# A change to a kernel

A Trainium2 kernel in raw Bass. Each change is traced through the code before it is run; then its result is given, and at the end why.

## The inputs

The reference program's inputs, by name, type and shape:

~~~text
x: float32 [16, 256, 256]
ctx_1024: float32 [16, 256, 256]
mask_BxS2_bk1: bool [16, 256]
L0_attn_A: float32 [64, 64]
L0_attn_Bm: float32 [256, 64]
L0_attn_W_imp: float32 [256, 64]
L0_attn_W_router: float32 [64, 256]
L0_attn_compress: float32 [64, 256, 128]
L0_attn_K: float32 [8192, 128]
L0_attn_V: float32 [8192, 256]
L0_xattn_Wq: float32 [256, 1024]
L0_xattn_Wkv: float32 [256, 2048]
L0_xattn_Wo: float32 [1024, 256]
L0_xattn_bo: float32 [256]
L0_ffn_controller: float32 [256, 32, 4]
L0_ffn_f1: float32 [256, 32, 4, 32]
L0_ffn_bias: float32 [32, 4, 32]
L0_ffn_f2: float32 [32, 4, 32, 256]
~~~

## The kernel

This version passes the check below. Parts that the changes do not touch are left out, as marked.

~~~python
from contextlib import ExitStack
import numpy as np
import concourse.bass as bass
from concourse import mybir
F32 = mybir.dt.float32
F32R = mybir.dt.float32r
U32 = mybir.dt.uint32
U8 = mybir.dt.uint8
ALU = mybir.AluOpType
ACT = mybir.ActivationFunctionType
AX = mybir.AxisListType.X
P = 128
B, S, D = 16, 256, 256
KT = D // P
TT = S // P
SD = 64
NC = 64
R = 128
NK = 8192
TOPK = 8
KW = 1024
H, DH = 16, 64
INNER = H * DH
NP = H // 2
# ... lines 25 to 27 left out
NG = B * S // GT
NT = B * S // P
NQ = SLOTS // 4
RAD = 16
EPS = 1e-5
K_SCALE = float(R) ** -0.5
# ... lines 34 to 40 stand in the diff
CH = 2048
NCH = NK // CH
PER = CH // CB
SCORES = NK // CB
# ... lines 45 to 49 left out
def turn_jobs(c):
# ... lines 51 to 56 left out
    if cross:
        jobs += [("Q", c, j) for j in range(4)]
    if prep:
        jobs += [("q", c + 2, 0)]
    if cross:
        jobs += [("PV", c, j) for j in range(NP // 2)]
# ... lines 63 to 69 left out
JOB = {key: n for n, key in enumerate(key for c in range(-3, B + 1) for key in turn_jobs(c))}
def build(nc, x, xT, xTs, ctxT, mcol, A, AT, BmT, WimpT, WrT, comp, KmT, V, Wq, Wk, Wv, Wo, bo, ctrl, f1, fb, f2,
          ident, eye2, spread, tie, cidx, out):
    rsc = nc.dram_tensor("den_scratch", [4, 2, 4, S], F32, kind="Internal").ap()
    scd = nc.dram_tensor("shared_compress", [B * KT, P * R], F32, kind="Internal").ap()
    x2d = nc.dram_tensor("x2_scratch", [B * S, D], F32, kind="Internal").ap()
    with ExitStack() as ctx:
        names = {}
        def sem(name):
            if name not in names:
                names[name] = ctx.enter_context(nc.semaphore(name))
            return names[name]
        def sb(stack, name, shape, dt=F32):
            return stack.enter_context(nc.sbuf_tensor(name, shape, dt))
        def ps(name, cols):
            return ctx.enter_context(nc.psum_tensor(name, [P, cols], F32))
        big = ps("score_bank", 4 * CB)
        side = ps("side_bank", 4 * CB)
        simb = side[:, 0:2 * CB]
        scp = [big[:, 0:2 * CB], big[:, 2 * CB:4 * CB]]
        sp_ = [simb[:, 0:CB], simb[:, CB:2 * CB]]
# ... lines 91 to 93 left out
        pp = [side[:, (2 + i) * CB:(3 + i) * CB] for i in range(2)]
        scb = [scp[0][:, 0:CB], scp[0][:, CB:2 * CB], scp[1][:, 0:CB]]
        den = scp[1][:, CB:CB + S]
        idn = sb(ctx, "identity", [P, P])
        neghalf = sb(ctx, "neghalf", [P, 2])
        main = ctx.enter_context(ExitStack())
        kh = sb(main, "keysT_hi", [P, NK], F32R)
        raw = main.enter_context(ExitStack())
        kraw = sb(raw, "keysT_raw", [P, NK])
        wraw = sb(raw, "comp_then_wqkv_raw", [P, 2, 3, KT, INNER])
        raw.close()
        kl = sb(main, "keysT_lo", [P, NK], F32R)
        wh, wl = sb(main, "wqkv_hi", [P, 3, KT, INNER], F32R), sb(main, "wqkv_lo", [P, 3, KT, INNER], F32R)
        wo = sb(main, "wo", [P, NP, D])
# ... lines 108 to 112 left out
        xt = sb(main, "xT_in", [P, KT, S])
# ... lines 114 to 116 left out
        pw = sb(pre, "A_pow", [P, RAD + 1, SD])
        qw = sb(pre, "A16_pow", [P, RAD + 1, SD])
        tpw = [sb(pre, f"AT_pow{i}", [SD, 2 * SD]) for i in range(8)]
        bmt = sb(pre, "Bm_T", [P, P])
        wit = sb(pre, "Wimp_T", [SD, D])
        wrt = sb(pre, "Wrouter_T", [P, KT, NC])
        ba = sb(pre, "Bm_A_pow", [P, KT, RAD, SD])
        gt = sb(pre, "scan_partial", [P, B, RAD])
        ht = sb(pre, "h_final_T", [SD, B])
        hm = sb(pre, "h_proj_diag", [P, KT, B, 32])
        impe = sb(pre, "importance", [P, S])
        imx = sb(pre, "imp_small", [P, 4])
        rte = sb(pre, "router_exp", [P, NT, NC])
        rmx = sb(pre, "router_max", [P, NT])
        rsm = sb(pre, "router_sum", [P, NT])
        rrc = sb(pre, "router_recip", [P, NT])
        uwd = sb(pre, "token_weight_diag", [P, TT, B * B])
# ... lines 134 to 137 left out
        cst = sb(pre, "comp_stage", [P, CH])
        scs = xs[:, 0, :, :, :].rearrange("p h b s -> p (h b s)")
        xs_step = xs[:, :, :, :, :].rearrange("p k h b (i n) -> p k h i b n", n=RAD)
        comp_at = [wraw[:, g // 3, g % 3, :, :].rearrange("p k c -> p (k c)") for g in range(6)]
# ... lines 142 to 147 stand in the diff
        cv = sb(work, "cand_val", [P, TT, NCH * 8])
        ci = sb(work, "cand_idx", [P, TT, NCH * 8], U32)
        cf = sb(work, "cand_idx_f", [P, NCH * 8])
        v8 = sb(work, "top_val", [P, TT, TOPK])
        p8 = sb(work, "top_pos", [P, TOPK], U32)
        eq = sb(work, "pos_onehot", [P, TOPK, NCH * 8])
        i8 = sb(work, "top_idx", [P, TT, TOPK], U32)
        nb = sb(work, "neg_max", [P, TT])
        w8 = sb(work, "top_weight", [P, TT, TOPK])
        wsum = sb(work, "weight_sum", [P, TT, 2])
        vg = sb(work, "v_rows", [P, TOPK, D])
        acc = sb(work, "x_sum", [P, TT, D])
        st = sb(work, "ln_stats", [P, TT, 6])
        ag = sb(work, "ln_aggr", [P, TT, 2])
        ve = sb(work, "ln_var", [P, TT])
        rs = sb(work, "ln_rstd", [P, TT])
        st2 = sb(work, "ln2_stats", [P, TT, 6])
        ag2 = sb(work, "ln2_aggr", [P, TT, 2])
        ve2 = sb(work, "ln2_var", [P, TT])
        rs2 = sb(work, "ln2_rstd", [P, TT])
        x1 = [sb(work, f"x1_{i}", [P, TT, D]) for i in range(2)]
        x1h = sb(work, "x1T_hi", [P, KT, S], F32R)
        shared = work.enter_context(ExitStack())
        rden = sb(shared, "den_recip", [P, S])
        shared.close()
# ... lines 173 to 180 stand in the diff
        exl = ctx.enter_context(ExitStack())
        xall = sb(exl, "x2_all", [P, B, 2, D])
        pma = sb(exl, "permT_all", [P, B * S])
# ... lines 184 to 192 left out
        dtt = sb(exl, "dispatchedT", [P, NT, KT, SLOTS, 4])
# ... lines 194 to 202 left out
        rs3 = [sb(d3, f"rstd3_{u}", [P, 1]) for u in range(U)]
        d3.close()
# ... lines 205 to 210 stand in the diff
        x2_g = x2d.rearrange("(j t p) d -> p j t d", p=P, t=2)
        f2_t = f2.rearrange("(j i) p d -> j p i d", i=2)
        out_t = out.rearrange("(n p) d -> n p d", p=P)
        block = ctx.enter_context(nc.Block())
        def need(eng, name, v):
            if v > 0:
                eng.wait_ge(sem(name), v)
        def job_bank(key):
            return pp[JOB[key] % 2]
        def job_free(eng, key):
            need(eng, f"proj_free{JOB[key] % 2}", JOB[key] // 2)
# ... lines 222 to 245 left out
        rt_bank = [sp_[0], sp_[1], bank4[:, 0, :], bank4[:, 2, :]]
        tr_bank = [bank4[:, 1, :], bank4[:, 3, :], sp_[0], sp_[1]]
        WCHUNKS = [(w, n, k) for n, w in ((2, Wv), (1, Wk), (0, Wq)) for k in range(KT)]
        @block.sync
        def _(sp):
            sp.dma_start(pw[:, 1, :], A).then_inc(sem("A_in"), 16)
            sp.dma_start(tpw[0][:, :], AT).then_inc(sem("A_in"), 16)
            sp.dma_start(bmt[:, :], BmT).then_inc(sem("bmt_in"), 16)
# ... lines 254 to 273 stand in the diff
                if 0 <= m < B:
                    need(sp, "ctx_lo", m)
                    sp.dma_start(ct[:, :, :], ctxT[:, :, m * S:(m + 1) * S]).then_inc(sem("ct_in"), 16)
# ... lines 277 to 282 left out
                if 0 < a + 1 < B:
                    if a >= 0:
                        job_full(sp, ("q", a, 0))
                    sp.dma_start(xt[:, :, :], xT[:, :, (a + 1) * S:(a + 2) * S]).then_inc(sem("xt_in"), 16)
# ... lines 287 to 297 left out
                for h in range(2):
                    n = 2 * c + h
                    if 0 <= c < B and n < 2 * B - 1:
# ... lines 301 to 303 left out
                        need(sp, "sim_full", NP * c + 4 * h + 4)
                        for o in range(2):
                            sp.dma_start(kt[64 * o:64 * o + 64, 4 * h:4 * h + 4, :],
                                         rsc[n % 4, o].unsqueeze(0).to_broadcast([64, 4, S])).then_inc(sem(f"rb_in{h}"), 16)
# ... lines 308 to 310 left out
            for n in range(NT):
                need(sp, "out_done", n + 1)
                sp.dma_start(out_t[n], xall[:, n // 2, n % 2, :]).then_inc(sem(f"out_stored{n % 4}"), 16)
            for u in range(4):
                sp.wait_ge(sem(f"out_stored{u}"), 16 * NT // 4)
        @block.tensor
        def _(pe):
            def mm(o, l, r, start=True, stop=True):
                return nc.tensor.matmul(o, l, r, start=start, stop=stop, skip_group_check=True)
            def mm3(o, lh, ll, rh, rl, first, last):
# ... lines 321 to 329 stand in the diff
                    pe.wait_ge(sem("pow_evac"), r)
                src, n = (pw, 1 << r) if r < 4 else (qw, 1 << (r - 4))
                m = 7 if r == 7 else n
                last = mm(scp[r % 2][:, 0:m * SD], tpw[r][:, :],
                          src[0:SD, 1:1 + m, :].rearrange("p a b -> p (a b)"))
                if r < 7:
                    last = mm(scp[r % 2][0:SD, 512:512 + 2 * SD], src[0:SD, n, :], tpw[r][:, :])
                last.then_inc(sem("pow_pe"), 1)
            def bm_powers(hf):
                for k in range(KT):
                    r = slice(k * SD, (k + 1) * SD)
                    last = mm((sp_, pp)[hf][k][:, :], bmt[r, :], pw[r, 8 * hf:8 * hf + 8, :].rearrange("p a b -> p (a b)"))
                last.then_inc(sem("ba_pe"), 1)
            def router(n):
                h, b0 = n // 2, n % 2 * 8
                for k in range(KT):
                    for o in range(2):
                        last = mm(rt_bank[n][o * NC:(o + 1) * NC, :], wrt[:, k, :], xs[:, k, h, b0 + o:b0 + 8:2, :],
                                  start=(k == 0), stop=(k == KT - 1))
                last.then_inc(sem("router_pe"), 1)
            def router_transpose(n):
                pe.wait_ge(sem("router_evac"), n + 1)
                for i in range(4):
# ... lines 353 to 398 stand in the diff
                    for c in range(4):
# ... lines 400 to 417 stand in the diff
            pe.wait_ge(sem("pre_dve"), PRE_DVE["nd_done"])
            for g in range(NG_SC):
                pe.wait_ge(sem(f"comp_in{g}"), 16)
                if g >= 4:
                    pe.wait_ge(sem(("sc_act", "sc_dve")[g % 2]), (g - 4) // 2 + 1)
                for c in range(4):
# ... lines 424 to 432 stand in the diff
                n, batch, tile, r = score_block(c, e)
                if not 0 <= batch < B:
                    return
# ... lines 436 to 441 stand in the diff
            def project(key, weight, cols, rh, rl):
                job_free(pe, key)
                for o in range(2):
                    cs = slice(cols + o * P, cols + (o + 1) * P)
                    for k in range(KT):
                        last = mm3(job_bank(key)[:, o * S:(o + 1) * S], wh[:, weight, k, cs], wl[:, weight, k, cs],
                                   rh[:, k, :], rl[:, k, :], k == 0, k == KT - 1)
                last.then_inc(full(key), 1)
            def x1_transpose(batch, tile):
                need(pe, "x1_done", TT * batch + tile + 1)
                need(pe, "exp_done", H * batch + tile - 1)
                for k in range(KT):
                    last = nc.tensor.transpose(sp_[tile][:, k * P:(k + 1) * P],
                                               x1[batch % 2][:, tile, k * P:(k + 1) * P], idn[:, :])
                last.then_inc(sem("x1T_pe"), 1)
            def sims(c, p):
                if p % 2 == 0:
                    job_done(pe, ("K", c, p // 2))
                    job_done(pe, ("Q", c, p // 2))
                need(pe, "exp_done", H * c + 2 * p)
                for k in range(KT):
                    for o in range(2):
                        r = slice(64 * o, 64 * o + 64)
                        last = mm(sp_[o][:, k * S:(k + 1) * S], kt[r, p, k * P:(k + 1) * P], qt[r, p, :])
                last.then_inc(sem("sim_full"), 1)
            def values(c, j):
# ... lines 468 to 471 left out
                job_free(pe, key)
                for p in (2 * j, 2 * j + 1):
                    need(pe, "clip_done", H * c + 2 * p + 2)
                    for k in range(KT):
                        for o in range(2):
                            h = 2 * p + o
                            last = mm(job_bank(key)[64 * o:64 * o + 64, (p % 2) * S:(p % 2 + 1) * S],
# ... lines 479 to 481 left out
            def denominators(c, h):
                need(pe, "rden_done", 2 * c + h)
                for j in range(2):
                    for k in range(KT):
                        for q in range(4):
                            last = mm(den[32 * q:32 * q + 32, :], sel[:, j, :],
# ... lines 488 to 490 left out
            def shared_q(batch):
                key = ("q", batch, 0)
                need(pe, "xt_in", 16 * (batch + 1))
                need(pe, "sct_in", 16 * (batch + 1))
                job_free(pe, key)
                for k in range(KT):
                    last = mm(job_bank(key)[:, 0:S], sct[:, k, :], xt[:, k, :], k == 0, k == KT - 1)
                last.then_inc(full(key), 1)
            def x2_transpose(j):
# ... lines 500 to 502 left out
                for t in range(2):
                    for k in range(KT):
                        last = nc.tensor.transpose(scb[0][:, (2 * k + t) * P:(2 * k + t + 1) * P],
                                                   xall[:, j, t, k * P:(k + 1) * P], idn[:, :])
                last.then_inc(sem("x2T_pe"), 1)
            def logit(j, bank):
# ... lines 509 to 511 left out
                for k in range(KT):
                    last = mm(bank, ctr[:, k, :], xbt[j % 2][:, k, :, :].rearrange("p t s -> p (t s)"), k == 0, k == KT - 1)
# ... lines 514 to 520 left out
            def project_v(batch, j):
                key, tile, hf = ("V", batch, j), j // 2, j % 2
                job_free(pe, key)
                for k in range(KT):
                    tc, cs = slice(tile * P, (tile + 1) * P), slice(hf * 512, (hf + 1) * 512)
# ... lines 526 to 531 stand in the diff
                shared_q(1)
                for e in range(12, 20):
# ... lines 534 to 548 left out
                x1_transpose(0, 0)
                for e in range(4):
# ... lines 551 to 557 stand in the diff
                for e in range(4, 8):
                    score(0, e)
                project(("Q", 0, 2), 0, 4 * P, x1h, x1l)
                sims(0, 0)
                project(("Q", 0, 3), 0, 6 * P, x1h, x1l)
                for e in range(8, 12):
                    score(0, e)
            for c in TURNS:
# ... lines 566 to 580 left out
                for tile in range(TT):
                    if out and p < B - 1:
# ... lines 583 to 585 left out
                        job_free(pe, key)
                        for n in range(NP):
                            last = mm(job_bank(key)[:, 0:D], qt[:, n, tile * P:(tile + 1) * P], wo[:, n, :],
                                      start=(n == 0), stop=(n == NP - 1))
# ... lines 590 to 600 left out
                if cross:
                    need(pe, "x1_lo", TT * (c + 1))
# ... lines 603 to 687 left out
            def inter_transpose(n):
                need(pe, "inter_evac", n - 2)
                for g in range(4):
                    for k in range(KT):
                        c0 = g * D + k * P
                        last = nc.tensor.transpose(set2[n % 3][:, c0:c0 + P], dtt[:, n, k, :, g], idn[:, :])
                last.then_inc(sem("inter_pe"), 1)
            def collect(n):
                need(pe, "inter_evac", n + 1)
                need(pe, "sum3", n - 1)
                for g in range(4):
                    t0 = n * P + GT * g
                    last = mm(pp[n % 2][GT * g:GT * (g + 1), 0:D], pma[:, t0:t0 + GT], it_[n % NI][:, g, :])
                last.then_inc(sem("comb_pe"), 1)
# ... lines 702 to 722 left out
            for n in range(-1, NT):
# ... lines 724 to 735 left out
                if n + 2 < NT:
                    last = perm_transpose(n + 2)
                if n == XN:
                    need(pe, "x2_done", B)
                    for t in range(2):
                        for k in range(KT):
                            last = nc.tensor.transpose(set4[0][:, 1 + 2 * t, D + k * P:D + (k + 1) * P],
                                                       xall[:, B - 1, t, k * P:(k + 1) * P], idn[:, :])
                if n == XN + 3:
                    for k in range(KT):
                        last = mm(set4[1][:, 3, D:2 * D], ctr[:, k, :],
                                  xbt[(B - 1) % 2][:, k, :, :].rearrange("p t s -> p (t s)"), k == 0, k == KT - 1)
                last.then_inc(sem(f"disp_pe{n % 2}"), 1)
            pe.wait_ge(sem("disp_act"), NT + 2)
            pe.wait_ge(sem("disp_dve"), NT)
# ... lines 751 to 754 left out
                if j >= 0:
                    expert_out(j)
# ... lines 757 to 767 stand in the diff
                             (idn[:, :], ident)):
                act.dma_start(dst, src).then_inc(sem("small_in"), 16)
            def key_hi(n):
                act.wait_ge(sem(f"k_in{n}"), 16)
                nc.scalar.copy(kh[:, n * KW:(n + 1) * KW], kraw[:, n * KW:(n + 1) * KW]).then_inc(sem("k_hi"), 1)
            def router_exp(n):
                act.wait_ge(sem("router_sub"), n + 1)
                nc.scalar.activation(rte[:, 8 * n:8 * n + 8, :], rte[:, 8 * n:8 * n + 8, :], ACT.Exp)\
                    .then_inc(sem("router_exp"), 1)
# ... lines 777 to 789 stand in the diff
            for dst, src in ((bob[:, :], bo), (cix[:, :, :], cidx), (mcu[:, :, :], mcol)):
                act.dma_start(dst, src).then_inc(sem("main_const"), 16)
# ... lines 792 to 805 stand in the diff
                act.wait_ge(sem("sc_pe"), g + 1)
                nc.scalar.copy(scs[:, g * 512:(g + 1) * 512], bank4[:, g % 4, :]).then_inc(sem("sc_act"), 1)
# ... lines 808 to 816 left out
            def score_out(c, e):
# ... lines 818 to 824 left out
                nc.scalar.copy(srow[n // PER % 2][:, i * CB:(i + 1) * CB], scb[n % 3]).then_inc(sem("score_evac"), 1)
            def x1_hi(batch, tile):
                need(act, "x1T_pe", TT * batch + tile + 1)
                nc.scalar.copy(x1h[:, :, tile * P:(tile + 1) * P],
                               sp_[tile][:, 0:D].rearrange("p (k s) -> p k s", k=KT)).then_inc(sem("x1_hi"), 1)
            def exps(c, p):
                need(act, "sim_full", NP * c + p + 1)
                for o in range(2):
                    i = H * c + 2 * p + o
                    need(act, "den_full", (i - NEX) // 8 + 1)
                    nc.scalar.activation(ex[i % NEX][:, :, :].rearrange("p k s -> p (k s)"), sp_[o][:, :],
                                         ACT.Exp, scale=A_SCALE).then_inc(sem("exp_done"), 1)
            def heads_out(key, to):
                job_full(act, key)
                nc.scalar.copy(to, job_bank(key)[:, :]).then_inc(free(key), 1)
# ... lines 840 to 846 left out
            def keys_out(c, j):
                heads_out(("K", c, j), kt[:, 2 * j:2 * j + 2, :].rearrange("p a s -> p (a s)"))
            def queries_out(c, j):
                heads_out(("Q", c, j), qt[:, 2 * j:2 * j + 2, :].rearrange("p a s -> p (a s)"))
            def v_out(batch, j):
                heads_out(("V", batch, j), vv[:, j // 2, 512 * (j % 2):512 * (j % 2) + 512])
            def q_out(batch):
                key = ("q", batch, 0)
                job_full(act, key)
                nc.scalar.copy(qth[batch % 2][:, :], job_bank(key)[:, 0:S]).then_inc(sem("q_hi"), 1)
# ... lines 857 to 896 left out
                    score_out(0, e)
                weights8(1, 0)
# ... lines 899 to 904 stand in the diff
                for j in range(4):
                    if c == 0:
# ... lines 907 to 936 left out
                for j in range(NP // 2):
# ... lines 938 to 940 left out
                    if cross and j:
                        heads_out(("PV", c, j - 1), qt[:, 2 * j - 2:2 * j, :].rearrange("p a s -> p (a s)"))
# ... lines 943 to 986 left out
            for n in range(-2, NT):
# ... lines 988 to 991 left out
                if n + 2 < NT:
# ... lines 993 to 1006 left out
            for n in range(NT):
                inter_out(n)
        @block.vector
        def _(dve):
            def after(name, ins, n):
                ins.then_inc(sem(name), 1)
                dve.wait_ge(sem(name), n)
            after("v_const", nc.vector.memset(hm[:, :, :, :], 0.0), 1)
            after("v_const", nc.vector.memset(neghalf[:, :], -0.5), 2)
            after("v_const", nc.vector.memset(nd[:, :, :], 0.0), 3)
            after("v_const", nc.vector.memset(uwd[:, :, :], 0.0), 4)
            def power(r):
                dve.wait_ge(sem("pow_pe"), r + 1)
                dst, n = (pw, 1 << r) if r < 4 else (qw, 1 << (r - 4))
                m = 7 if r == 7 else n
                last = nc.vector.tensor_copy(dst[:, n + 1:n + 1 + m, :].rearrange("p a b -> p (a b)"),
                                             scp[r % 2][:, 0:m * SD])
                if r < 7:
                    last = nc.vector.tensor_copy(tpw[r + 1][:, :], scp[r % 2][0:SD, 512:512 + 2 * SD])
                if r == 3:
                    last = nc.vector.tensor_copy(qw[:, 1, :], scp[r % 2][:, 7 * SD:8 * SD])
                last.then_inc(sem("pow_evac"), 1)
            def router(n):
                dve.wait_ge(sem("routerT_pe"), n + 1)
                src = tr_bank[n].rearrange("p (g n) -> p g n", n=NC)
                after("router_max", nc.vector.tensor_reduce(rmx[:, 8 * n:8 * n + 8], src, AX, ALU.max), n + 1)
                nc.vector.tensor_tensor(rte[:, 8 * n:8 * n + 8, :], src,
                                        rmx[:, 8 * n:8 * n + 8].unsqueeze(2).to_broadcast([P, 8, NC]),
                                        ALU.subtract).then_inc(sem("router_sub"), 1)
            def router_sum(n):
# ... lines 1037 to 1048 stand in the diff
            for k in range(KT):
# ... lines 1050 to 1077 stand in the diff
            after("nw_chain", nc.vector.reciprocal(nws[:, 2:3], nws[:, 1:2]), 3)
            for o in range(2):
                last = nc.vector.tensor_scalar(nwd[:, o, :], pp[0][0:B, 0:NC], nws[:, 2:3], None, ALU.mult)
            last.then_inc(sem("pre_dve"), 1)
            dve.wait_ge(sem("pre_pe"), PRE_PE["nwT_pe"])
            for k in range(KT):
                last = nc.vector.tensor_copy(nd[k * NC:(k + 1) * NC, :, k], pp[1][k * NC:(k + 1) * NC, 0:B])
            last.then_inc(sem("pre_dve"), 1)
# ... lines 1086 to 1092 stand in the diff
            for j in range(2):
                last = nc.vector.memset(sel[:, j, 16 * j:16 * j + 16], 1.0)
            last.then_inc(sem("main_ready"), 1)
# ... lines 1096 to 1100 left out
            def candidates(c, s, between=None):
                g = NCH * TT * c + 2 * NCH + AHEAD // PER + s
                batch, tile, i = g // (NCH * TT), g // NCH % TT, g % NCH
                if not 0 <= batch < B:
                    return
                cs = slice(8 * i, 8 * i + 8)
# ... lines 1107 to 1113 stand in the diff
                own(nc.vector.max(v8[:, tile, :], cv[:, tile, :]))
                nc.vector.tensor_scalar(nb[:, tile:tile + 1], v8[:, tile, 0:1], -K_SCALE, None, ALU.mult)
                own(nc.vector.max_index(p8[:, :], v8[:, tile, :], cv[:, tile, :]))
                nc.vector.tensor_tensor(cf[:, :], ci[:, tile, :], cix[:, 0, :], ALU.add)
                own(nc.vector.tensor_tensor(eq[:, :, :], cix[:, 1, :].unsqueeze(1).to_broadcast([P, TOPK, NCH * 8]),
                                            p8[:, :].unsqueeze(2).to_broadcast([P, TOPK, NCH * 8]), ALU.is_equal))
                own(nc.vector.tensor_tensor(eq[:, :, :], eq[:, :, :],
                                            cf[:, :].unsqueeze(1).to_broadcast([P, TOPK, NCH * 8]), ALU.mult))
                with nc.allow_low_precision(reason="one index below 2^24 and zeros: exact"):
                    nc.vector.tensor_reduce(i8[:, tile, :], eq[:, :, :], AX, ALU.add).then_inc(sem("idx_done"), 1)
            def value_sum(batch, tile, ks):
                if ks[0] == 0:
                    need(dve, "w8_exp", TT * batch + tile + 1)
                    own(nc.vector.reciprocal(wsum[:, tile, 1:2], wsum[:, tile, 0:1]))
                    own(nc.vector.tensor_scalar(w8[:, tile, :], w8[:, tile, :], wsum[:, tile, 1:2], None, ALU.mult))
                    need(dve, f"xn_in{tile}", 16 * (batch + 1))
                    need(dve, "vg_in", 16 * TOPK * (TT * batch + tile + 1))
                for k in ks:
                    own(nc.vector.scalar_tensor_tensor(acc[:, tile, :], vg[:, k, :], w8[:, tile, k:k + 1],
                                                       acc[:, tile, :], ALU.mult, ALU.add))
                if ks[-1] == TOPK - 1:
                    own(nc.vector.bn_stats(st[:, tile, :], acc[:, tile, :]))
                    own(nc.vector.bn_aggr(ag[:, tile, :], st[:, tile, :]))
                    nc.vector.tensor_scalar(ve[:, tile:tile + 1], ag[:, tile, 1:2], EPS, None, ALU.add)\
                        .then_inc(sem("sum_done"), 1)
            def value_norm(batch, tile):
                need(dve, "rstd1", TT * batch + tile + 1)
                need(dve, "x2_stored", 16 * min(batch - 1, NS))
                nc.vector.tensor_scalar(x1[batch % 2][:, tile, :], acc[:, tile, :], ag[:, tile, 0:1],
                                        rs[:, tile:tile + 1], ALU.subtract, ALU.mult).then_inc(sem("x1_done"), 1)
            def x1_lo(batch, tile):
                need(dve, "x1_hi", TT * batch + tile + 1)
                need(dve, "rden_stored", 16 * 2 * batch)
# ... lines 1147 to 1152 stand in the diff
                need(dve, "rden_stored", 16 * n)
                nc.vector.reciprocal(rden[:, :], den).then_inc(sem("rden_done"), 1)
            def x2_norm(batch):
                need(dve, "rstd2", batch + 1)
                z = x1[batch % 2]
                for tile in range(TT):
                    to = z[:, tile, :] if batch < NS else xall[:, batch, tile, :]
                    last = nc.vector.tensor_scalar(to, z[:, tile, :], ag2[:, tile, 0:1],
                                                   rs2[:, tile:tile + 1], ALU.subtract, ALU.mult)
                last.then_inc(sem("x2_done"), 1)
            def residual2(batch, tile, z):
                key = ("WO", batch, tile)
                job_full(dve, key)
                nc.vector.tensor_tensor(z[:, tile, :], job_bank(key)[:, 0:D], z[:, tile, :], ALU.add)\
                    .then_inc(free(key), 1)
            def perm(j, bank):
# ... lines 1169 to 1171 left out
                src = bank.rearrange("p (g t) -> p g t", t=GT)
                after("logits", nc.vector.tensor_tensor(lg[:, :, :], src,
                                                        tiet[:, :].unsqueeze(1).to_broadcast([P, 8, GT]), ALU.add), j + 1)
                own(nc.vector.tensor_reduce(mx[:, :], lg[:, :, :], AX, ALU.max))
                after("perm_done", nc.vector.tensor_tensor(
# ... lines 1177 to 1183 left out
            for c in TURNS:
# ... lines 1185 to 1187 left out
                if cross and c:
                    value_sum(c, 1, range(TOPK))
                    x1_lo(c, 0)
                    value_norm(c, 1)
                candidates(c, 0)
# ... lines 1193 to 1196 left out
                if c > 0 and cross:
                    x1_lo(c, 1)
# ... lines 1199 to 1203 left out
                candidates(c, 1)
# ... lines 1205 to 1210 left out
                candidates(c, 2)
                select(c, (3,))
                if prep:
                    key = ("q", a, 0)
                    need(dve, "q_hi", a + 1)
                    nc.vector.tensor_tensor(qtl[a % 2][:, :], job_bank(key)[:, 0:S],
# ... lines 1217 to 1219 left out
                candidates(c, 3)
                select(c, (4, 5))
                if mid and c:
                    value_sum(m, 0, range(TOPK))
                candidates(c, 4)
                if c == 0:
                    value_sum(m, 0, range(TOPK))
# ... lines 1227 to 1229 left out
                if mid:
                    merge(m, 1)
                    value_norm(m, 0)
                candidates(c, 5)
# ... lines 1234 to 1236 left out
                if c == B - 1:
                    job_done(dve, ("PV", c, 2))
                    job_done(dve, ("PV", c, 3))
                    for i in range(2):
                        hs = slice(4 + 2 * i, 6 + 2 * i)
                        need(dve, "spread_pe", i + 1)
                        nc.vector.tensor_tensor(qt[:, hs, :], qt[:, hs, :],
                                                sp_[i].rearrange("p (a s) -> p a s", s=S), ALU.mult).then_inc(sem("ot_last"), 1)
# ... lines 1245 to 1253 stand in the diff
                need(dve, "ffn2_pe", q // 2 - 1)
                nc.vector.tensor_scalar(hb[q % 4][:, :], pp[q % 2][:, 0:NG], fbt[:, q:q + 1], 0.0, ALU.add, ALU.max)\
# ... lines 1256 to 1263 left out
            def residual(n):
# ... lines 1265 to 1267 left out
                after("sum3", nc.vector.tensor_tensor(z, pp[n % 2][:, 0:D], z, ALU.add), n + 1)
# ... lines 1269 to 1271 left out
            def norm3(n):
# ... lines 1273 to 1276 left out
                nc.vector.tensor_scalar(z, z, ag3[u][:, 0:1], rs3[u][:, :], ALU.subtract,
                                        ALU.mult).then_inc(sem("out_done"), 1)
            for n in range(NT):
# ... lines 1280 to 1293 left out
            for n in range(NT + 2):
                if n < NT:
# ... lines 1296 to 1299 left out
        def _(pool):
            for n in range(NK // KW):
                pool.wait_ge(sem("k_hi"), n + 1)
                ks = slice(n * KW, (n + 1) * KW)
                nc.gpsimd.tensor_tensor(kl[:, ks], kraw[:, ks], kh[:, ks].bitcast(F32), ALU.subtract)\
                    .then_inc(sem("k_lo"), 1)
# ... lines 1306 to 1400 left out
        "xT": tiled(x.T),
# ... lines 1402 to 1437 left out
~~~

## The check

Each version is built for the chip and then run in the instruction-level simulator with its race detector on. The run must end, and the outputs must be finite and agree with the reference within bounds. A version can fail by a data race, a semaphore race, a deadlock, NaN or inf, wrong values, a read of memory that it has not written, or a refusal by the build. The simulator fills memory that was never written with NaN and refuses most reads of bytes that still belong to an earlier tile.

## Change 1, to the kernel above

~~~diff
--- before.py
+++ after.py
@@ -34,7 +34,7 @@
 A_SCALE = float(DH) ** -0.5
 E_LO, E_HI = float(np.exp(np.float32(-5.0))), float(np.exp(np.float32(5.0)))
 PRE_PE = {k: n + 1 for n, k in enumerate(("scan1", "scan2", "hproj", "imp_pe", "impT_pe", "nw_pe", "nwT_pe"))}
-PRE_DVE = {k: n + 1 for n, k in enumerate(("scan1_evac", "scan2_evac", "hm_evac", "imp_max", "imp_sm", "uw_done",
+PRE_DVE = {k: n + 1 for n, k in enumerate(("scan1_evac", "scan2_evac", "hm_evac", "imp_max", "imp_sm", "uw0", "uw1",
                                            "nw_done", "nd_done"))}
 NG_SC = 8
 CB = 512
@@ -142,6 +142,8 @@
         comp_at += [cst[:, :], wo[:, :, :].rearrange("p n d -> p (n d)")]
         pre.close()
         work = main.enter_context(ExitStack())
+        kt = sb(work, "kT", [P, NP, S])
+        qt = sb(work, "qT_heads", [P, NP, S])
         qth = [sb(work, f"qT_hi{i}", [P, S], F32R) for i in range(2)]
         qtl = [sb(work, f"qT_lo{i}", [P, S], F32R) for i in range(2)]
         srow = [sb(work, f"score_row{i}", [P, CH]) for i in range(2)]
@@ -173,8 +175,6 @@
         x1l = sb(work, "x1T_lo", [P, KT, S], F32R)
         ct = sb(work, "ctxT_in", [P, KT, S])
         cth, ctl = sb(work, "ctx_hi", [P, KT, S], F32R), sb(work, "ctx_lo", [P, KT, S], F32R)
-        kt = sb(work, "kT", [P, NP, S])
-        qt = sb(work, "qT_heads", [P, NP, S])
         vv = sb(work, "v", [P, KT, INNER])
         ex = [sb(work, f"exp{i}", [P, KT, S]) for i in range(NEX)]
         main.close()
@@ -205,6 +205,7 @@
         V_rows = V
         scd_v = scd.rearrange("(b k) (p r) -> b p k r", k=KT, r=R)
         scd_st = scd.rearrange("q (o g c w) -> o c q g w", o=2, g=4, c=4)
+        scd_b0 = scd.rearrange("q (o g c w) -> o q c g w", o=2, g=4, c=4)[1]
         xn_v = x.rearrange("(b t p) d -> b t p d", p=P, t=TT)
         rsc_v = rsc.rearrange("n o (j e) s -> n e o j s", j=2, e=2)
         x2_v = x2d.rearrange("(b t p) d -> b p t d", p=P, t=TT)
@@ -254,20 +255,27 @@
             for q in range(4):
                 h, bs = q // 2, slice(q % 2 * 8, q % 2 * 8 + 8)
                 sp.dma_start(xs[:, :, h, bs, :], xTs[:, :, h, bs, :]).then_inc(sem(f"xs_in{q}"), 16)
+            sp.dma_start(xt[:, :, :], xT[:, :, 0:S]).then_inc(sem("xt_in"), 16)
             for g in range(NG_SC):
                 sp.dma_start(comp_at[g], comp[:, g * CH:(g + 1) * CH]).then_inc(sem(f"comp_in{g}"), 16)
-            for half in range(2):
-                sp.wait_ge(sem("sc_act"), 2 * half + 2)
-                sp.wait_ge(sem("sc_dve"), 2 * half + 2)
+            def store_rows(half, r0, done):
                 for c in range(4):
-                    sp.dma_start(scd_st[half, c], scs[32 * c:32 * c + 32, half * CH:(half + 1) * CH])\
-                        .then_inc(sem("sc_stored"), 16)
-            sp.dma_start(xt[:, :, :], xT[:, :, 0:S]).then_inc(sem("xt_in"), 16)
-            sp.wait_ge(sem("sc_stored"), 16 * NG_SC)
+                    sp.dma_start(scd_st[half, c][r0:], scs[32 * c + r0:32 * c + 32, half * CH:(half + 1) * CH])\
+                        .then_inc(sem(done), 16)
+            sp.wait_ge(sem("sc_act"), 2)
+            sp.wait_ge(sem("sc_dve"), 2)
+            store_rows(0, 0, "sc0_stored")
+            sp.wait_ge(sem("sc_act"), 4)
+            sp.wait_ge(sem("sc_dve"), 4)
+            for k in range(KT):
+                sp.dma_start(scd_b0[k], scs[k:P:32, CH:2 * CH]).then_inc(sem("sc0_stored"), 16)
+            sp.wait_ge(sem("sc0_stored"), 16 * 6)
             sp.dma_start(sct[:, :, :], scd_v[0]).then_inc(sem("sct_in"), 16)
+            store_rows(1, KT, "sc_stored")
             for n, (w, i, k) in enumerate(WCHUNKS):
                 sp.dma_start(wraw[:, 1, i, k, :], w[:, k * INNER:(k + 1) * INNER]).then_inc(sem(f"w_in{n}"), 16)
             sp.dma_start(wo[:, :, :], Wo).then_inc(sem("wo_in"), 16)
+            sp.wait_ge(sem("sc_stored"), 16 * 4)
             sp.wait_ge(sem("main_ready"), 1)
             for c in TURNS:
                 m, a, p = c + 1, c + 2, c - 1
@@ -321,9 +329,9 @@
                 mm(o, lh, rh, start=first, stop=False)
                 mm(o, lh, rl, start=False, stop=False)
                 return mm(o, ll, rh, start=False, stop=last)
-            def warm(n):
+            def warm(n, bank):
                 for _ in range(n):
-                    mm(pp[0][:, 0:P], hm[:, 0, 0:4, :].rearrange("p b m -> p (b m)"),
+                    mm(bank[:, 0:P], hm[:, 0, 0:4, :].rearrange("p b m -> p (b m)"),
                        hm[:, 1, 0:4, :].rearrange("p b m -> p (b m)"))
             def power(r):
                 if r:
@@ -353,46 +361,52 @@
                     last = nc.tensor.transpose(tr_bank[n][:, i * P:(i + 1) * P], rtT[:, n, i * P:(i + 1) * P], idn[:, :])
                 last.then_inc(sem("routerT_pe"), 1)
             pe.wait_ge(sem("v_const"), 1)
-            warm(6)
+            warm(6, pp[0])
             pe.wait_ge(sem("A_in"), 32)
-            for r in range(4):
-                power(r)
-                warm(1 + r // 2)
-            pe.wait_ge(sem("bmt_in"), 16)
+            power(0)
+            warm(1, pp[0])
+            power(1)
             pe.wait_ge(sem("small_in"), 16 * 5)
-            power(4)
-            bm_powers(0)
-            power(5)
-            bm_powers(1)
-            power(6)
-            pe.wait_ge(sem("ba_evac"), 2)
             pe.wait_ge(sem("xs_in0"), 16)
             router(0)
-            power(7)
+            power(2)
+            warm(1, pp[0])
+            power(3)
             pe.wait_ge(sem("xs_in1"), 16)
             router(1)
+            def scan(steps):
+                for i in steps:
+                    for k in range(KT):
+                        last = mm(pp[0][k * SD:(k + 1) * SD, 0:B * RAD], ba[:, k, RAD - 1 - i, :],
+                                  xs_step[:, k, i // 8, i % 8, :, :], start=(i == 0), stop=(i == RAD - 1))
+                return last
+            pe.wait_ge(sem("bmt_in"), 16)
+            pe.wait_ge(sem("pow_evac"), 4)
+            bm_powers(1)
+            pe.wait_ge(sem("router_evac"), 2)
+            bm_powers(0)
+            power(4)
+            power(5)
             pe.wait_ge(sem("ba_evac"), 4)
-            pe.wait_ge(sem("xs_in2"), 16)
-            pe.wait_ge(sem("xs_in3"), 16)
-            for i in range(RAD):
-                for k in range(KT):
-                    last = mm(pp[0][k * SD:(k + 1) * SD, 0:B * RAD], ba[:, k, RAD - 1 - i, :],
-                              xs_step[:, k, i // 8, i % 8, :, :], start=(i == 0), stop=(i == RAD - 1))
-            last.then_inc(sem("pre_pe"), 1)
+            for q in range(2, 4):
+                pe.wait_ge(sem(f"xs_in{q}"), 16)
+            scan(range(0, 8))
+            power(6)
+            scan(range(8, RAD)).then_inc(sem("pre_pe"), 1)
+            power(7)
+            router_transpose(0)
+            router(2)
+            router_transpose(1)
+            pe.wait_ge(sem("pre_dve"), PRE_DVE["scan1_evac"])
             pe.wait_ge(sem("pow_evac"), 8)
-            router(2)
-            router_transpose(0)
-            pe.wait_ge(sem("pre_dve"), PRE_DVE["scan1_evac"])
             for j in range(RAD):
                 last = mm(pp[1][0:SD, 0:B], qw[:, RAD - 1 - j, :], gt[:, :, j], start=(j == 0), stop=(j == RAD - 1))
             last.then_inc(sem("pre_pe"), 1)
-            router(3)
             pe.wait_ge(sem("pre_dve"), PRE_DVE["scan2_evac"])
             for k in range(KT):
                 last = mm(pp[1][:, 32 + k * B:32 + (k + 1) * B], wit[:, k * P:(k + 1) * P], ht[:, :])
             last.then_inc(sem("pre_pe"), 1)
-            router_transpose(1)
-            router_transpose(2)
+            router(3)
             pe.wait_ge(sem("pre_dve"), PRE_DVE["hm_evac"])
             for j in range(4):
                 for k in range(KT):
@@ -400,18 +414,21 @@
                         b = 4 * c + j
                         last = mm(pp[0][32 * c:32 * c + 32, 0:S], hm[:, k, b, :], xs[:, k, :, b, :],
                                   start=(j == 0 and k == 0), stop=(j == 3 and k == KT - 1))
+                if j < 2:
+                    router_transpose(2 + j)
             last.then_inc(sem("pre_pe"), 1)
-            router_transpose(3)
+            warm(5, pp[1])
             pe.wait_ge(sem("pre_dve"), PRE_DVE["imp_sm"])
             for t in range(TT):
                 last = nc.tensor.transpose(pp[1][:, t * P:(t + 1) * P], impe[:, t * P:(t + 1) * P], idn[:, :])
             last.then_inc(sem("pre_pe"), 1)
-            pe.wait_ge(sem("pre_dve"), PRE_DVE["uw_done"])
             for t in range(TT):
+                pe.wait_ge(sem("pre_dve"), PRE_DVE[f"uw{t}"])
                 for b in range(B):
                     last = mm(pp[0][0:B, 0:NC], uwd[:, t, b * B:(b + 1) * B], rte[:, t * B + b, :],
                               start=(t == 0 and b == 0), stop=(t == TT - 1 and b == B - 1))
             last.then_inc(sem("pre_pe"), 1)
+            warm(3, pp[1])
             pe.wait_ge(sem("pre_dve"), PRE_DVE["nw_done"])
             nc.tensor.transpose(pp[1][:, 0:B], nwd[:, :, :].rearrange("p o n -> p (o n)"), idn[0:B, 0:B])\
                 .then_inc(sem("pre_pe"), 1)
@@ -424,9 +441,9 @@
                     last = mm(bank4[32 * c:32 * c + 32, g % 4, :], nd[:, :, :].rearrange("p b k -> p (b k)"),
                               comp_at[g][:, c * 512:(c + 1) * 512])
                 last.then_inc(sem("sc_pe"), 1)
+            warm(22, pp[1])
             pe.wait_ge(sem("sc_act"), 4)
             pe.wait_ge(sem("sc_dve"), 4)
-            pe.wait_ge(sem("k_lo"), NK // KW)
             pe.wait_ge(sem("main_const"), 16 * 3)
             pe.wait_ge(sem("main_ready"), 1)
             def score(c, e):
@@ -436,6 +453,8 @@
                 if tile == 0 and r == 0:
                     job_done(pe, ("q", batch, 0))
                 need(pe, "score_evac", n - 2)
+                if batch == 0 and tile == 0:
+                    need(pe, "k_lo", r * CB // KW + 1)
                 kc, tc = slice(r * CB, (r + 1) * CB), slice(tile * P, (tile + 1) * P)
                 hi, lo = qth[batch % 2][:, tc], qtl[batch % 2][:, tc]
                 mm3(scb[n % 3], hi, lo, kh[:, kc], kl[:, kc], True, True).then_inc(sem("score_full"), 1)
@@ -526,6 +545,9 @@
                     last = mm3(job_bank(key)[:, :], cth[:, k, tc], ctl[:, k, tc], wh[:, 2, k, cs],
                                wl[:, 2, k, cs], k == 0, k == KT - 1)
                 last.then_inc(full(key), 1)
+            def fill(n):
+                for _ in range(n):
+                    mm(sp_[0][:, 2 * P:3 * P], idn[:, :], idn[:, :])
             def ramp():
                 for e in range(12):
                     score(-1, e)
@@ -551,7 +573,9 @@
                     score(0, e)
                 project(("K", 0, 2), 1, 4 * P, cth, ctl)
                 project(("K", 0, 3), 1, 6 * P, cth, ctl)
+                fill(10)
                 x1_transpose(0, 1)
+                fill(7)
                 need(pe, "x1_lo", TT)
                 for j in range(2):
                     project(("Q", 0, j), 0, 2 * j * P, x1h, x1l)
@@ -757,11 +781,13 @@
             busy(5)
             unit_done(pe, NQ - 2)
             unit_done(pe, NQ - 1)
-            for n in range(-2, NT):
-                if n + 2 < NT:
-                    inter_transpose(n + 2)
-                if n >= 0:
-                    collect(n)
+            for n in range(-2, NT, 2):
+                for i in range(2):
+                    if n + 2 < NT:
+                        inter_transpose(n + 2 + i)
+                for i in range(2):
+                    if n >= 0:
+                        collect(n + i)
         @block.scalar
         def _(act):
             for dst, src in ((pw[:, 0, :], eye2), (qw[:, 0, :], eye2), (wrt[:, :, :], WrT), (wit[:, :], WimpT),
@@ -777,13 +803,13 @@
             def router_out(n):
                 act.wait_ge(sem("router_pe"), n + 1)
                 nc.scalar.copy(rtT[:, n, :], rt_bank[n]).then_inc(sem("router_evac"), 1)
-            for hf in range(2):
-                act.wait_ge(sem("ba_pe"), hf + 1)
+            router_out(0)
+            router_out(1)
+            for n, hf in enumerate((1, 0)):
+                act.wait_ge(sem("ba_pe"), n + 1)
                 for k in range(KT):
                     nc.scalar.copy(ba[:, k, 8 * hf:8 * hf + 8, :].rearrange("p a b -> p (a b)"), (sp_, pp)[hf][k][:, :])\
                         .then_inc(sem("ba_evac"), 1)
-            router_out(0)
-            router_out(1)
             act.wait_ge(sem("xs_in3"), 16)
             for n in range(NK // KW):
                 act.dma_start(kraw[:, n * KW:(n + 1) * KW], KmT[:, n * KW:(n + 1) * KW]).then_inc(sem(f"k_in{n}"), 16)
@@ -792,14 +818,14 @@
             key_hi(0)
             router_out(2)
             router_exp(0)
+            router_exp(1)
             router_out(3)
             key_hi(1)
-            router_exp(1)
             router_exp(2)
+            router_exp(3)
             act.wait_ge(sem("pre_dve"), PRE_DVE["imp_max"])
             nc.scalar.activation(impe[:, :], pp[0][:, 0:S], ACT.Exp, bias=imx[:, 0:1], accum_out=imx[:, 1:2])\
                 .then_inc(sem("imp_exp"), 1)
-            router_exp(3)
             for n in range(2, NK // KW):
                 key_hi(n)
             for g in range(0, NG_SC, 2):
@@ -899,6 +925,8 @@
             for c in TURNS:
                 m, a = c + 1, c + 2
                 cross, mid, prep = (0 <= b < B for b in (c, m, a))
+                if c == -1:
+                    act.wait_ge(sem("sc_stored"), 16 * 4)
                 if c == -1:
                     ramp()
                     continue
@@ -1037,12 +1065,14 @@
                 dve.wait_ge(sem("router_exp"), n + 1)
                 nc.vector.tensor_reduce(rsm[:, 8 * n:8 * n + 8], rte[:, 8 * n:8 * n + 8, :], AX, ALU.add)\
                     .then_inc(sem("router_sum"), 1)
-            for r in range(8):
+            for r in range(7):
                 power(r)
             dve.wait_ge(sem("pre_pe"), PRE_PE["scan1"])
             nc.vector.tensor_copy(gt[:, :, :].rearrange("p b j -> p (b j)"), pp[0][:, 0:B * RAD])\
                 .then_inc(sem("pre_dve"), 1)
+            power(7)
             router(0)
+            router(1)
             dve.wait_ge(sem("pre_pe"), PRE_PE["scan2"])
             nc.vector.tensor_copy(ht[:, :], pp[1][0:SD, 0:B]).then_inc(sem("pre_dve"), 1)
             dve.wait_ge(sem("pre_pe"), PRE_PE["hproj"])
@@ -1050,28 +1080,32 @@
                 last = nc.vector.tensor_copy(hm[:, k, :, :].rearrange("p (c j) m -> p c (j m)", j=4)[:, :, 0:4 * 32:33],
                                              pp[1][:, 32 + k * B:32 + (k + 1) * B].rearrange("p (c j) -> p c j", j=4))
             last.then_inc(sem("pre_dve"), 1)
-            router(1)
-            router(2)
+            def token_weights(t):
+                dve.wait_ge(sem("pre_pe"), PRE_PE["impT_pe"])
+                nc.vector.tensor_tensor(
+                    uwd[:, t, 0:B * B:B + 1].rearrange("p (c j) -> p c j", j=4),
+                    rrc[:, t * B:(t + 1) * B].rearrange("p (c j) -> p c j", j=4),
+                    pp[1][:, t * P:(t + 1) * P].rearrange("p (c m) -> p c m", c=4)[:, :, 0:4], ALU.mult)\
+                    .then_inc(sem("pre_dve"), 1)
+            def router_recip(t):
+                dve.wait_ge(sem("router_sum"), 2 * t + 2)
+                after("router_rec", nc.vector.reciprocal(rrc[:, t * B:(t + 1) * B], rsm[:, t * B:(t + 1) * B]), t + 1)
             router_sum(0)
             router_sum(1)
+            router_recip(0)
+            router(2)
+            router(3)
+            router_sum(2)
             dve.wait_ge(sem("pre_pe"), PRE_PE["imp_pe"])
             nc.vector.tensor_reduce(imx[:, 0:1], pp[0][:, 0:S], AX, ALU.max, negate=True)\
                 .then_inc(sem("pre_dve"), 1)
-            router(3)
+            router_sum(3)
             dve.wait_ge(sem("imp_exp"), 1)
             after("imp_rec", nc.vector.reciprocal(imx[:, 2:3], imx[:, 1:2]), 1)
             nc.vector.tensor_scalar(impe[:, :], impe[:, :], imx[:, 2:3], None, ALU.mult).then_inc(sem("pre_dve"), 1)
-            router_sum(2)
-            router_sum(3)
-            dve.wait_ge(sem("router_sum"), 4)
-            after("router_rec", nc.vector.reciprocal(rrc[:, :], rsm[:, :]), 1)
-            dve.wait_ge(sem("pre_pe"), PRE_PE["impT_pe"])
-            for t in range(TT):
-                last = nc.vector.tensor_tensor(
-                    uwd[:, t, 0:B * B:B + 1].rearrange("p (c j) -> p c j", j=4),
-                    rrc[:, t * B:(t + 1) * B].rearrange("p (c j) -> p c j", j=4),
-                    pp[1][:, t * P:(t + 1) * P].rearrange("p (c m) -> p c m", c=4)[:, :, 0:4], ALU.mult)
-            last.then_inc(sem("pre_dve"), 1)
+            router_recip(1)
+            token_weights(0)
+            token_weights(1)
             dve.wait_ge(sem("pre_pe"), PRE_PE["nw_pe"])
             after("nw_chain", nc.vector.tensor_reduce(nws[:, 0:1], pp[0][0:B, 0:NC], AX, ALU.add), 1)
             after("nw_chain", nc.vector.tensor_scalar(nws[:, 1:2], nws[:, 0:1], 1e-8, None, ALU.add), 2)
@@ -1086,7 +1120,6 @@
             for g in range(1, NG_SC, 2):
                 dve.wait_ge(sem("sc_pe"), g + 1)
                 nc.vector.tensor_copy(scs[:, g * 512:(g + 1) * 512], bank4[:, g % 4, :]).then_inc(sem("sc_dve"), 1)
-            dve.wait_ge(sem("sc_stored"), 16 * NG_SC)
             dve.wait_ge(sem("main_const"), 16 * 3)
             nc.vector.tensor_scalar(ub[:, :, :], mcu[:, :, :], E_HI, E_LO, ALU.mult, ALU.max)
             after("sel_done", nc.vector.memset(sel[:, :, :], 0.0), 1)
@@ -1107,7 +1140,7 @@
                 need(dve, "score_evac", PER * (g + 1))
                 own(nc.vector.max(cv[:, tile, cs], srow[g % 2][:, :]))
                 if between is not None:
-                    x1_lo(between, 1)
+                    between()
                 nc.vector.max_index(ci[:, tile, cs], cv[:, tile, cs], srow[g % 2][:, :]).then_inc(sem("cand_done"), 1)
             def merge(batch, tile):
                 need(dve, "cand_done", NCH * (TT * batch + tile + 1))
@@ -1147,6 +1180,9 @@
                 ts = slice(tile * P, (tile + 1) * P)
                 nc.vector.tensor_tensor(x1l[:, :, ts], sp_[tile][:, 0:D].rearrange("p (k s) -> p k s", k=KT),
                                         x1h[:, :, ts].bitcast(F32), ALU.subtract).then_inc(sem("x1_lo"), 1)
+            def first_sum():
+                value_sum(0, 1, range(TOPK))
+                value_norm(0, 1)
             def den_inverse(c, h):
                 n = 2 * c + h
                 need(dve, "den_full", n + 1)
@@ -1245,9 +1281,9 @@
                 candidates(c, 6)
                 if c == -1:
                     x1_lo(m, 0)
-                    value_sum(m, 1, range(TOPK))
-                    value_norm(m, 1)
-                candidates(c, 7, m if c == -1 else None)
+                candidates(c, 7, first_sum if c == -1 else None)
+                if c == -1:
+                    x1_lo(m, 1)
                 select(c, (12, 13))
             def hidden(q):
                 need(dve, "ffn1_pe", q + 1)
~~~

### Trace

1. The diff in order.
- PRE_DVE: `uw_done` splits into `uw0`, `uw1`.
- `kt`, `qt` move to the front of `work`.
- `scd_b0` is a new view of the DRAM scratch.
- SP: `xt` loads earlier, batch 0's rows are stored first on `sc0_stored`, and the remaining second-half rows go out later on `sc_stored`.
- PE prologue: `warm` takes a bank, and routers, powers, `bm_powers` and scans are reordered.
- PE: the single `k_lo` wait becomes one inside `score`, and `fill` writes `sp_[0]` columns 256 to 383.
- Tail: transposes and collects go in pairs.
- ACT: router and `ba` copies are reordered, and an `sc_stored` wait is added at c == -1.
- DVE: the prologue is reordered, the `sc_stored` wait is removed, and `first_sum` sits inside `candidates(-1, 7)`.

2. Counts of `pre_dve`. DVE increments in the order scan1 1, scan2 2, hm 3, imp_max 4, imp_sm 5, token weights 6 and 7, nw 8, nd 9. The tuple gives the same numbers. `router_recip(0)` waits for `router_sum` 2 after sums 0 and 1; `router_recip(1)` waits for 4. Both counts match.

3. Can the prologue deadlock? PE runs power 0, 1, router 0, power 2, 3, router 1, `bm_powers(1)`, then waits for `router_evac` 2. ACT does `router_out(0)` and `(1)` first. It then copies `enumerate((1, 0))`: `ba_pe` 1 for half 1, 2 for half 0, the PE's order. DVE does power 0 to 6, then scan1. PE issues power 6 within the scan, and power 7 needs `pow_evac` 7. DVE then takes power 7 and routers 0, 1, whose transposes PE issued before it waits for `scan1_evac`. ACT's `router_exp(1)` needs `router_sub` 2, which follows nothing that waits on `router_out(3)`. Transposes 2 and 3 need `router_evac` 3 and 4, both reachable from router(2) and router(3). No cycle appears.

4. PSUM banks in the prologue. The definition of `bank4` is left out; read as the four banks of `big`, router(2) uses bank 0. Power 6 used it, and power 7's wait for `pow_evac` 7 covers the evacuation. Transpose 0 uses bank 1, under the same wait. Router(3) uses bank 2, last used by power 7, and PE has waited for `pow_evac` 8. `bm_powers(0)` takes `sp_` after `router_evac` 2. The split scan keeps `start` at i == 0 only, and nothing else goes into `pp[0]` between its halves. The Trainium skill's PSUM page says a flag clears one bank only, so power 6 in another bank does not disturb the sum.

5. `warm` on `pp[1]`. The five come after `hm_evac`, when DVE has finished `pp[1]`. The three come after PE waited for `uw1`, so both `token_weights` reads are over, and DVE then reads `pp[0]`. The 22 follow `nd_done`. They read `hm`, which later work tiles may cover. A covering `srow` is written only after `score_full`, and matmuls complete in program order, so those reads are over.

6. Per-tile weights. `wait uw0` precedes writes to `pp[0]`, last read by the importance Exp, which precedes imp_sm. DVE then writes `uwd[:, 1]` while PE reads `uwd[:, 0]`: separate bytes.

7. Scratch stores. `scs[k:P:32, CH:2*CH]` is partitions k, 32+k, 64+k, 96+k, row q = k for c = 0 to 3. `scd_b0[k]` is [4, 4, 512], 8192 elements, equal to 4 × 2048. First-half stores give 4 × 16 and the two rows 2 × 16, so 96 is the full total. `scd_v[0]` reads rows 0 and 1 with both halves landed. `store_rows(1, KT)` writes rows 2 to 31 and reads partitions 32c+2 onward, four DMAs, total 64. Both waits use full totals, as the Trainium skill's DMA page asks.

8. Who may overwrite `scs` while the late stores read it? A guess, since some sizes are left out, puts `scs` near 48 to 65 KiB of the region. Its second half meets tiles of `work`. `ct` is loaded by SP behind `wait_ge(sc_stored, 64)`. ACT waits for 64 before `ramp()`. DVE's x1 tiles depend on `rstd1`, which follows ACT's `w8_exp`, and on `x1_hi` from ACT, hence on that wait. The weight DMAs overwrite comp chunks only after `sc_act` 4 and `sc_dve` 4.

9. `k_lo`. r = 0 needs 1, r = 7 needs 4, r = 15 needs 8 = NK // KW. Tile 0 of batch 0 therefore passes through all eight before any later tile. Closed.

10. Does `first_sum` block? It waits on `w8_exp`, `vg_in`, `xn_in0/1` and `rstd1` after the `max` of candidates 7. The old code met the same waits just before that call. The only new ordering is that `score_evac` for that group now precedes the sum. ACT's order there is left out, so the printed lines show no cycle. `x1_lo(0, 1)` follows; PE's `x1_lo` 2 comes after `x1_transpose(0, 1)`, which needs only `x1_done` 2, supplied inside.

11. `fill(10)`. It writes `sp_[0][:, 256:384]`, while ACT's `x1_hi(0, 0)` and DVE's `x1_lo(0, 0)` read `sp_[0][:, 0:256]`. The bytes are disjoint but the bank is the same, and the PSUM page says such overlap in time collides. Is it ordered? PE has since done `score(0, 0..3)` and K projections 2 and 3. Score 3 requires score 0's evacuation; if, as is usual for two `srow` buffers, that waits for candidates 6 (line left out), it leaves `x1_lo(0, 0)` as DVE's next instruction. That is a 256-element read, while PE still runs a score and 24 matmuls. No printed semaphore orders the read with `fill`, but the distance is large. `fill(7)` follows `x1_done` 2, which DVE reaches after `x1_lo(0, 0)`. The second transpose is read from `sp_[1]`. A possible fault, unlikely in time.

12. Tail. n = -2 transposes 0 and 1. n = 0 transposes 2 and 3 (3 needs `inter_evac` 1), then collects 0 and 1. n = 28 transposes 30 and 31; n = 30 only collects. Transpose n+3 needs `inter_out(n)`, whose `it_` slot waits at most for a collect already issued. No cycle.

13. Weighing. The counts, stores and slot reuse close. The riskiest access is `fill(10)` in the bank of `x1_lo(0, 0)`, held apart by disjoint columns and the intervening scores and projections rather than by a semaphore. The move of `kt` and `qt` also shifts overlaps with tiles whose lines are left out. The forecast is a pass, with a bank conflict as the main alternative.

Verdict before the run: it passes the check (chance of passing: 62 in 100).

### Result

The version failed with a data race.

~~~text
PsumBankConflict: PSUM bank conflict (core 0): PE WRITE(side_bank) and the earlier DVE READ(side_bank) both use PSUM bank 4, partitions 0-31, and nothing orders them: the earlier instruction is DVE instruction #109 and engine PE is only synchronized with DVE instructions through #108.
Prior Instruction I-12631 : DVE TensorTensor wait:S[x1_hi]>=1 out=[dt.float32r@x1T_lo_set:[[512, 128], [256, 2], [1, 128]]] in=[dt.float32@side_bank_set:[[2048, 128], [1, 256]], dt.float32@x1T_hi_set:[[512, 128], [256, 2], [1, 128]]] op=AluOpType.subtract  update:S[x1_lo]++1
Current Instruction I-1110 :  PE Matmult out=[dt.float32@side_bank_set+256:[[2048, 128], [1, 128]]] in=[dt.float32@identity_set:[[128, 128], [1, 128]], dt.float32@identity_set:[[128, 128], [1, 128]]] start_tensor_calc=True stop_tensor_calc=True tile_size=(128, 128) tile_position=(0, 0) 
~~~

## Trying a fix

Step 11 found this pair. The current instruction writes `side_bank` from column 256 in bank 4: `fill(10)`. The prior one is `x1_lo(0, 0)`, DVE #109; PE is ordered only through #108. PE needs `x1_lo` 1 before `fill(10)`, which also covers ACT's `x1_hi(0, 0)`.

~~~diff
--- before.py
+++ after.py
@@ -574,4 +574,5 @@
                 project(("K", 0, 2), 1, 4 * P, cth, ctl)
                 project(("K", 0, 3), 1, 6 * P, cth, ctl)
+                need(pe, "x1_lo", 1)
                 fill(10)
                 x1_transpose(0, 1)
~~~

Count 1 of `x1_lo` is tile 0's, and it follows `x1_hi` 1, so both reads of bank 4 end before the fills. No new cycle arises: the following `x1_transpose(0, 1)` already waits for `x1_done` 2, which DVE reaches in `first_sum`, after `x1_lo(0, 0)`. `fill(7)` is covered too. The remaining risk is a later fault in the moved `kt` and `qt`, the late stores or the paired tail. Chance of passing: 82 in 100.

The patched version passed the check.

The run confirms that the wait closes the reported pair and that no fault hidden behind it fails the check; the patched version was not run on a chip. The patch cures the fault with one wait. It gives up the freedom of the ten `fill(10)` matmuls to start before `x1_lo(0, 0)` ends, and keeps the rest of the change.

## Why change 1 failed

The deciding rule, from the Trainium skill's PSUM page, goes by bank and quadrant; disjoint columns do not help. Before the change PE wrote nothing to this bank between `x1_transpose(0, 0)` and `sims(0, 0)`, which follows `need(pe, "x1_lo", TT)`. A chip can be harmed: the page reports error 1004 and wrong reads when such accesses overlap in time. Whether these two do was not run.

The trace in hindsight. Step 11 reached the exact pair and the same bank, and stated "No printed semaphore orders the read with `fill`". It then closed it with "the distance is large", using an assumed wait for candidates 6 that is not printed. Even that assumption ended before `x1_lo(0, 0)`, so it ordered nothing. Work in between on PE is not a wait on DVE. The check asks for an order, so the step already held a failure unless a line left out supplied the order, and it named none that did; step 13 demoted it to "the main alternative".

The printed code pointed to it: the only `x1_lo` wait of PE printed in the ramp, `need(pe, "x1_lo", TT)`, stands after both fills. An order through ACT's left-out lines could not be excluded by reading; the message shows that there is none.

Step 5 also closed the reads of `hm` by the 22 warm matmuls on a guess that `srow` is what covers it; no layout sum was made. Step 8's "48 to 65 KiB" is likewise not derived, and it is wrong: `scs` starts at the front of the region, and its second half meets `qt`. Step 10 is loose in two places: `value_sum(0, 1, ...)` waits for `xn_in1` only, and the later `score_evac` wait is not the only new ordering, since `x1_lo(0, 1)` now also follows the `max_index` of candidates 7. The patched version leaves all of these places unchanged and passes the check.

To carry over. When filler matmuls are added to keep the PE busy, list every read and write by another engine in the target PSUM bank and the quadrants that the filler writes, and find a chain of waits, direct or through a third engine, that orders each of them with the filler; disjoint columns and intervening PE work do not order them.
